# A change to a kernel

A Trainium2 kernel in Tile for eight cores. Each change is traced through the code before it is run; then its result is given, and at the end why.

## The inputs

From the reference program:

~~~python
kernel_name = 'mk_adj_resnorm_d2_adj_r2_18570c'
_drawn_inputs = setup_float32
def setup_float32(seed: int=0):
    np.random.seed(seed)
    _w = jnp.asarray
    def _rec_inputs():
        import jax
        import jax.numpy as jnp
        _gk = jax.random.key(0)
        x = -0.0005207 + 1.001 * jax.random.normal(jax.random.fold_in(_gk, 1), (4096, 128), jnp.float32)
        _a = jax.random.bernoulli(jax.random.fold_in(_gk, 2), 0.00390625, (4096, 4096))
        _a = jnp.logical_or(_a, jnp.swapaxes(_a, -1, -2))
        _a = jnp.logical_or(_a, jnp.eye(4096, dtype=bool))
        _af = _a.astype(jnp.float32)
        _af = _af * jax.random.uniform(jax.random.fold_in(_gk, 3), (4096, 4096), jnp.float32, 0.05, 5.41998)
        adj = _af
        return (x, adj)
    x, adj = _rec_inputs()
    def _L0_gnn_setup():
        import jax, jax.numpy as jnp
        import numpy as np
        N = 4096
        C = 128
        key = jax.random.key(0)
        k1, k2, k3 = jax.random.split(key, 3)
        x = jax.random.normal(k1, (N, C), dtype=jnp.float32)
        evals = jax.random.uniform(k2, (N,), dtype=jnp.float32)
        evecs = jax.random.normal(k3, (N, N), dtype=jnp.float32)
        t = jnp.ones((1,), dtype=jnp.float32)
        return {'x': x, 'evals': evals, 'evecs': evecs, 't': t}
    _L0_gnn_all = _L0_gnn_setup()
    _L0_gnn_in = {k: v for k, v in _L0_gnn_all.items() if k in ('evals', 't')}
    del _L0_gnn_all
    def _L1_gnn_setup():
        import jax, jax.numpy as jnp
        import numpy as np
        key = jax.random.key(0)
        k1, k2, k3, k4 = jax.random.split(key, 4)
        N, H = (4096, 128)
        inputs = jax.random.normal(k1, (N, H), dtype=jnp.float32)
        adj = jax.random.uniform(k2, (N, N), dtype=jnp.float32)
        W = jax.random.normal(k3, (H, H), dtype=jnp.float32)
        b = jax.random.normal(k4, (H,), dtype=jnpp.float32) if False else jax.random.normal(k4, (H,), dtype=jnp.float32)
        return {'inputs': inputs, 'adj': adj, 'W': W, 'b': b}
    _L1_gnn_all = _L1_gnn_setup()
    _L1_gnn_in = {k: v for k, v in _L1_gnn_all.items() if k in ('W', 'b')}
    del _L1_gnn_all
    return {'x': x, 'adj': adj, 'L0_gnn_evals': _L0_gnn_in['evals'], 'L0_gnn_t': _L0_gnn_in['t'], 'L1_gnn_W': _L1_gnn_in['W'], 'L1_gnn_b': _L1_gnn_in['b']}
def setup_float32(seed=0):
    import zlib
    import numpy as np
    out = dict(_drawn_inputs(seed))
    spreads = {}
    factors = {}
    for name, (base, spread) in spreads.items():
        noise = np.random.default_rng([zlib.crc32(name.encode()), seed]).standard_normal(out[name].shape)
        drawn = base * np.exp(spread * noise) if base else spread * noise
        out[name] = jnp.asarray(drawn.astype(out[name].dtype))
    for name, factor in factors.items():
        out[name] = (out[name] * factor).astype(out[name].dtype)
    return out
def setup_inputs():
    return {k: jnp.asarray(v).astype(jnp.bfloat16) for k, v in setup_float32(0).items()}
~~~

## The kernel

This version passes the check below.

~~~python
import concourse.bass as bass
from concourse import mybir
from concourse.libnrt import PhysicalAddress, logical_to_physical_core_id
from concourse.replica_groups import get_dma_mask_from_physical
G = [list(range(8))]
WIDTH = [64, 64, 64, 32, 32]
START = [0, 64, 0, 64, 96]
BF = mybir.dt.bfloat16
F32 = mybir.dt.float32
F32R = mybir.dt.float32r
ALU = mybir.AluOpType
ACTF = mybir.ActivationFunctionType
ENG = mybir.EngineType
def input_shard_spec():
    return {
        "adj": (None, ("core_a", "core_b", "hbm")),
        "L0_gnn_evals": (("core_a", "core_b", "hbm"),),
    }
def common(phys, src):
    mask = 0xFFFF
    for dst in phys:
        mask &= get_dma_mask_from_physical(src, dst)
    return mask
def split(mask, n):
    bits = [1 << e for e in range(16) if mask >> e & 1]
    return [sum(bits[k::n]) for k in range(n)]
def kernel(tc, ins, outs):
    nc = tc.nc
    with (
        tc.sbuf_pool(name="sb", bufs=1) as sb,
        tc.psum_pool(name="pmm", bufs=4) as pmm,
        tc.psum_pool(name="prd", bufs=4) as prd,
    ):
        r1 = [sb.tile([128, 9, 129], BF, name=f"r1_{i}") for i in range(4)]
        r2 = [sb.tile([128, 8, 2, w], BF, name=f"r2_{i}") for i, w in enumerate(WIDTH)]
        og = [sb.tile([64, 8, 2, 128], BF, name=f"og_{i}") for i in range(4)]
        xa = [sb.tile([128, 4 - q, 512], BF, name=f"xa{q}") for q in range(2)]
        outs_all = [t[:] for t in xa] + [t[:, 0:8, :] for t in r1] + [t[:] for t in r2 + og]
        with tc.collective(replica_groups=G, shared_outs=outs_all, sems=15) as cc:
            with tc.manual_schedule(engines={ENG.PE, ENG.SP, ENG.Pool, ENG.DVE, ENG.Activation}):
                body(nc, tc, cc, sb, pmm, prd, xa, r1, r2, og, ins, outs[0])
def body(nc, tc, cc, sb, pmm, prd, xa, r1, r2, og, ins, out):
    x, adj, ev, t_in = ins["x"], ins["adj"], ins["L0_gnn_evals"], ins["L0_gnn_t"]
    W, b = ins["L1_gnn_W"], ins["L1_gnn_b"]
    ones = sb.tile([128, 128], BF, name="ones")
    ident = sb.tile([128, 128], BF, name="ident")
    ident32 = sb.tile([128, 128], F32R, name="ident32")
    nc.vector.memset(ones[:], 1.0)
    x0 = sb.tile([128, 512], BF, name="x0")
    xo = [sb.tile([128, 512], BF, name=f"xo{q}") for q in range(2)]
    A = [sb.tile([128, 4, 512], BF, name=f"A{j}") for j in range(8)]
    queued = []
    def after(load, earlier):
        info = mybir.DependencyInfo(mybir.DependencyClass.Sync, mybir.DependencyReason.DATA)
        tc.add_manual_dep(load.ins, earlier.ins.name, info, reason="pace the loads")
    def paced(load):
        if len(queued) > 3:
            after(load, queued[-4])
        queued.append(load)
    def load_a(j, i0, i1, eng):
        paced(
            eng.dma_start(
                out=A[j][:, i0:i1, :],
                in_=adj[j * 512 : (j + 1) * 512, :].rearrange("(p i) k -> p i k", p=128)[:, i0:i1, :],
            )
        )
    def x_rows(j, p0, p1):
        return x[j * 512 : (j + 1) * 512, :].rearrange("(p i) c -> p (i c)", p=128)[p0:p1, :]
    def share(s):
        late = [[(5, 0, 64), (5, 64, 96)], [(5, 96, 128), (6, 0, 64)], [(6, 64, 128), (7, 0, 32)], [(7, 32, 64), (7, 64, 128)]]
        return [[(1 + s, 0, 128)], late[s]]
    ev_sb = sb.tile([128, 4], BF, name="ev_sb")
    t_sb = sb.tile([128, 1], BF, name="t_sb")
    def load_share(s, q, eng, earlier=None):
        for j, p0, p1 in share(s)[q]:
            load = eng.dma_start(out=xo[q][p0:p1, :], in_=x_rows(j, p0, p1))
            if earlier is not None:
                after(load, earlier)
    first_load = nc.sync.dma_start(out=x0[:], in_=x_rows(0, 0, 128))
    for arm in tc.SwitchCoreId([ENG.Activation], n=256):
        load_share(arm.logical % 4, 0, nc.scalar)
    queued += [first_load, first_load]
    load_a(0, 0, 2, nc.sync)
    load_a(0, 2, 4, nc.sync)
    for j in range(1, 8):
        if j == 3:
            for arm in tc.SwitchCoreId([ENG.Activation], n=256):
                load_share(arm.logical % 4, 1, nc.scalar, queued[3])
            nc.scalar.dma_start(out=ev_sb[:], in_=ev[:].rearrange("(p k) -> p k", p=128))
            nc.scalar.dma_start(out=t_sb[:], in_=t_in[:].unsqueeze(0).to_broadcast([128, 1]))
        load_a(j, 0, 2, nc.sync)
        if j < 7:
            load_a(j, 2, 4, nc.sync)
        else:
            load_a(j, 2, 3, nc.sync)
            load_a(j, 3, 4, nc.sync)
    nc.gpsimd.affine_select(
        out=ident[:], in_=ones[:], compare_op=ALU.is_equal, fill=0.0, base=0,
        pattern=[[-1, 128]], channel_multiplier=1,
    )
    nc.gpsimd.tensor_copy(ident32[:], ident[:])
    def x_of(j):
        return x0 if j == 0 else xa[(j - 1) // 4][:, (j - 1) % 4, :]
    pairs = {i: sb.tile([128, 5, 129], BF, name=f"pairs{i}") for i in (2, 3)}
    def own(i):
        return pairs[i][:, 4, :] if i in pairs else r1[i][:, 8, :]
    def send_x(q):
        for arm in tc.SwitchCoreId([ENG.Pool], n=256):
            node, rank = arm.node_id_4, arm.logical % 8
            first = rank // 4 * 4
            phys = [
                logical_to_physical_core_id(arm.logical - rank + first + r, node, trn_type="TRN2") for r in range(4)
            ]
            addr = [PhysicalAddress.from_phys(p, node_id=node) for p in phys]
            masks = [common(phys, p) for p in phys]
            sem = cc.sems[13 + q]
            for j, p0, p1 in share(rank - first)[q]:
                cc.remote_dma_fused(
                    [
                        bass.RemoteDMATransfer(
                            dma_engine_mask=masks[rank - first], srcs=[xo[q][p0:p1, :]],
                            dsts=[
                                bass.Dst(xa[q][p0:p1, (j - 1) % 4, :], rid=d.rid, pnc=d.pnc, write_sem=sem.sem)
                                for d in addr
                            ],
                        )
                    ]
                )
            sent = sum(m.bit_count() * len(share(r)[q]) for r, m in enumerate(masks))
            cc.wait_inc(sem, sent, acquire=[xa[q][:]])
            if q == 1:
                for i in range(4):
                    nc.gpsimd.tensor_copy(own(i)[:, 0:128], x_of(rank)[:, i * 128 : (i + 1) * 128])
    send_x(0)
    W_sb = sb.tile([128, 128], BF, name="W_sb")
    b_sb = sb.tile([128, 128], BF, name="b_sb")
    nc.sync.dma_start(out=W_sb[:], in_=W[:, :])
    nc.sync.dma_start(out=b_sb[:], in_=b[:].unsqueeze(0).to_broadcast([128, 128]))
    nt = sb.tile([128, 1], F32, name="nt")
    coef = sb.tile([128, 4], F32, name="coef")
    st1 = [sb.tile([128, 2, 6], F32, name=f"sta{i}") for i in range(4)]
    st2 = [sb.tile([128, 2, 6], F32, name=f"stb{i}") for i in range(4)]
    for st in st1 + st2:
        nc.vector.memset(st[:, 1, :], 0.0)
        nc.vector.memset(st[:, 1, 2:3], 128e-5)
    mhalf = sb.tile([128, 1], F32, name="mhalf")
    nc.vector.memset(mhalf[:], -0.5)
    for i in range(4):
        nc.vector.memset(own(i)[:, 128:129], 1.0)
    AT = [sb.tile([128, 4, 2, 4, 128, 2], BF, name=f"AT{j}") for j in range(2)]
    y = [sb.tile([128, 129], BF, name=f"y{k}") for k in range(4)]
    for k in range(4):
        nc.vector.memset(y[k][:, 128:129], 1.0)
    warm = pmm.tile([128, 128], F32, name="mm")
    for _ in range(29):
        nc.tensor.matmul(warm[:], lhsT=ones[:], rhs=ones[:], start=True, stop=True)
    xs = [prd.tile([128, 512], F32, name="rd") for _ in range(4)]
    def p1(j, i):
        Av = A[j][:].rearrange("p i (q four) -> p i four q", four=4)
        for kt in range(4):
            nc.tensor.matmul(
                xs[kt][:, 0:128], lhsT=Av[:, i, kt, :], rhs=x_of(j)[:, i * 128 : (i + 1) * 128],
                start=(j == 0 and i == 0), stop=(j == 7 and i == 3), skip_group_check=True,
            )
    def tpose(j, ih, eng):
        Av = A[j][:].bitcast(F32R).rearrange("p i (q h) -> p i h q", h=2)
        tp = pmm.tile([128, 2, 2, 128], F32R, name="mm")
        for i2 in range(2):
            for h in range(2):
                nc.tensor.transpose(tp[:, h, i2, :], Av[:, 2 * ih + i2, h, :], ident32[:])
        dst = AT[j // 4][:, j % 4, :, 2 * ih : 2 * ih + 2, :, :].rearrange("p h i n two -> p h (i n two)")
        src = tp[:].bitcast(BF).rearrange("p h i n -> p h (i n)")
        if eng == 0:
            nc.vector.tensor_copy(dst, src)
        else:
            nc.scalar.copy(dst, src)
    tpose(0, 0, 0)
    for j in range(8):
        if j == 1:
            send_x(1)
            tpose(1, 0, 0)
        for ih in range(2):
            p1(j, 2 * ih)
            if (j, ih) == (7, 1):
                break
            p1(j, 2 * ih + 1)
            if j < 7 and ih + j > 0 and (j, ih) != (1, 0):
                tpose(j, ih, ih)
        if j == 5:
            nc.vector.tensor_scalar(out=nt[:], in0=t_sb[:], scalar1=1e-8, scalar2=-1.0, op0=ALU.max, op1=ALU.mult)
            nc.scalar.activation(coef[:], ev_sb[:], ACTF.Exp, scale=nt[:, 0:1])
    p1(7, 3)
    for q in range(2):
        nc.vector.tensor_scalar(
            out=y[2 * q][:, 0:128], in0=xs[2 * q][:, 0:128], scalar1=coef[:, 2 * q : 2 * q + 1], scalar2=None, op0=ALU.mult
        )
        nc.scalar.activation(y[2 * q + 1][:, 0:128], xs[2 * q + 1][:, 0:128], ACTF.Copy, scale=coef[:, 2 * q + 1 : 2 * q + 2])
    tpose(7, 0, 0)
    tpose(7, 1, 1)
    s1 = [sb.tile([128, 8, 129], BF, name=f"s1_{i}") for i in range(4)]
    def p2(i, js):
        for j0, j1 in js:
            mp = pmm.tile([128, 3, 129], F32, name="mm")
            turns = [(j, kt) for j in range(j0, j1) for kt in range(4)]
            if (i, j0) == (0, 0):
                turns.sort(key=lambda t: t[1])
            for n, (j, kt) in enumerate(turns):
                nc.tensor.matmul(
                    mp[:, j - j0, :], lhsT=AT[j // 4][:, j % 4, kt // 2, i, :, kt % 2], rhs=y[kt][:],
                    start=(n == 0), stop=(kt == 3), skip_group_check=True,
                )
            nc.scalar.copy(s1[i][:, j0:j1, :], mp[:, 0 : j1 - j0, :])
    sems = list(cc.sems)
    sem_n = [0]
    def send(dst, src, **kw):
        sem = sems[sem_n[0]]
        sem_n[0] += 1
        inc = cc.remote_dma_broadcast_einops(dst, src, remote_sem=sem, **kw)
        cc.wait_inc(sem, inc, acquire=[dst])
    def send1(i):
        send(r1[i][:, 0:8, :], s1[i][:], rearrange="R p S f -> S p R f")
    x1d = [sb.tile([128, 130], BF, name=f"x1_{i}") for i in range(4)]
    xd = [sb.tile([128, 130], BF, name=f"xd_{i}") for i in range(4)]
    x1 = [t[:, 0:128] for t in x1d]
    xr = [t[:, 0:128] for t in xd]
    dn = [t[:, 128:130].bitcast(F32) for t in xd]
    rdeg = [sb.tile([128, 1], F32, name=f"rdeg{i}") for i in range(4)]
    ddeg = [sb.tile([128, 128], BF, name=f"ddeg{i}") for i in range(4)]
    def red1_dve(i):
        v = sb.tile([128, 129], F32, name=f"v{i}")
        parts = r1[i]
        if i in pairs:
            parts = pairs[i]
            nc.vector.tensor_tensor(out=parts[:, 0:4, :], in0=r1[i][:, 0:4, :], in1=r1[i][:, 4:8, :], op=ALU.add)
        nc.vector.tensor_reduce(
            out=v[:], in_=parts[:].rearrange("p r c -> p c r"), axis=mybir.AxisListType.X, op=ALU.add
        )
        return v
    mva = [sb.tile([128, 2], F32, name=f"mva{i}") for i in range(4)]
    nmean = sb.tile([128, 1], F32, name="nmean")
    rsa = [sb.tile([128, 1], F32, name=f"rsa{i}") for i in range(4)]
    def ln1_stats(i, v):
        nc.vector.bn_stats(out=st1[i][:, 0, :], in_=v[:, 0:128])
        nc.vector.tensor_copy(x1d[i][:, 128:130].bitcast(F32), v[:, 128:129])
        nc.vector.bn_aggr(out=mva[i][:], in_=st1[i][:].rearrange("p g s -> p (g s)"))
        nc.gpsimd.tensor_tensor(out=rsa[i][:], in0=mva[i][:, 1:2], in1=mhalf[:], op=ALU.pow)
        if i == 2:
            nc.vector.tensor_scalar(out=nmean[:], in0=mva[i][:, 0:1], scalar1=-1.0, scalar2=None, op0=ALU.mult)
            nc.scalar.activation(v[:, 0:128], v[:, 0:128], ACTF.Identity, bias=nmean[:, 0:1])
    def ln1_apply(i, v):
        if i == 2:
            nc.scalar.activation(x1[i], v[:, 0:128], ACTF.Copy, scale=rsa[i][:, 0:1])
        else:
            nc.vector.tensor_scalar(
                out=x1[i], in0=v[:, 0:128], scalar1=mva[i][:, 0:1], scalar2=rsa[i][:, 0:1],
                op0=ALU.subtract, op1=ALU.mult,
            )
        for k, (w, n0) in enumerate(zip(WIDTH, START)):
            if i // 2 == k // 2 or (i // 2, k) == (1, 4):
                d0 = i % 2 * w + (64 if k == 4 else 0)
                nc.sync.dma_start(out=xd[min(k, 3)][d0 : d0 + w, :], in_=x1d[i][n0 : n0 + w, :])
    def add_identity(kts):
        for arm in tc.SwitchCoreId([ENG.Pool], n=256):
            rank = arm.logical % 8
            for kt in kts:
                diag = AT[rank // 4][:, rank % 4, kt // 2, kt, :, kt % 2]
                nc.gpsimd.tensor_tensor(out=diag, in0=diag, in1=ident[:], op=ALU.add)
    H = [(0, 3), (3, 6), (6, 8)]
    p2(0, H)
    send1(0)
    p2(1, H)
    send1(1)
    p2(2, H)
    v0 = red1_dve(0)
    ln1_stats(0, v0)
    send1(2)
    add_identity([0, 1, 2])
    v1 = red1_dve(1)
    p2(3, [(0, 3), (3, 5), (5, 7), (7, 8)])
    ln1_apply(0, v0)
    ln1_stats(1, v1)
    send1(3)
    add_identity([3])
    v2 = red1_dve(2)
    ln1_apply(1, v1)
    acc = {}
    s2 = [sb.tile([128, 8, 2, w], BF, name=f"s2_{i}") for i, w in enumerate(WIDTH)]
    def moving(i, h, kt):
        ih, n0 = i // 2 if i < 3 else 1, START[i]
        return AT[h][:, :, kt // 2, 2 * ih : 2 * ih + 2, n0 : n0 + WIDTH[i], kt % 2]
    def p3(i, kts):
        if i not in acc:
            pool, name = (prd, "rd") if i == 0 else (pmm, "mm")
            acc[i] = [pool.tile([128, 4, 2, 64], F32, name=name) for _ in range(2)]
        for h in range(2):
            for kt in kts:
                nc.tensor.matmul(
                    acc[i][h][:], lhsT=x1[kt], rhs=moving(i, h, kt), start=(kt == 0), stop=(kt == 3)
                )
    def fin3(i):
        nc.vector.tensor_copy(s2[i][:, 0:4, :, :], acc[i][0][:])
        nc.scalar.copy(s2[i][:, 4:8, :, :], acc[i][1][:])
        send(r2[i][:], s2[i][:], rearrange="R p S i f -> S p R i f")
    acc3 = [None]
    def p3_fill(turns):
        if acc3[0] is None:
            acc3[0] = prd.tile([128, 8, 2, 32], F32, name="rd")
        for kt, h in turns:
            nc.tensor.matmul(
                acc3[0][:, 4 * h : 4 * h + 4, :, :], lhsT=x1[kt], rhs=moving(3, h, kt),
                start=(kt == 0 and h == 0), stop=(kt == 3), skip_group_check=True,
            )
        if turns[-1] == (3, 1):
            nc.scalar.copy(s2[3][:], acc3[0][:])
            send(r2[3][:], s2[3][:], rearrange="R p S i f -> S p R i f")
    def p3_last(i, j0, j1):
        a = pmm.tile([128, j1 - j0, 2, 32], F32, name="mm")
        h = j0 // 4
        for kt in range(4):
            nc.tensor.matmul(
                a[:], lhsT=x1[kt], rhs=moving(i, h, kt)[:, j0 - 4 * h : j1 - 4 * h], start=(kt == 0), stop=(kt == 3)
            )
        (nc.vector.tensor_copy if j1 == 6 else nc.scalar.copy)(s2[i][:, j0:j1, :, :], a[:])
        if j1 == 8:
            send(r2[i][:], s2[i][:], rearrange="R p S i f -> S p R i f")
    rs = [sb.tile([128, 4, 128], BF, name=f"rs{i}") for i in range(2)]
    def red2(i):
        flat = r2[i][:].rearrange("p r i f -> p r (i f)")
        nc.vector.tensor_tensor(out=rs[i][:], in0=flat[:, 0:4, :], in1=flat[:, 4:8, :], op=ALU.add)
    def dprep(i):
        nc.vector.reciprocal(out=rdeg[i][:], in_=dn[i])
        if i == 2:
            nc.vector.tensor_scalar(out=rdeg[i][:], in0=rdeg[i][:], scalar1=-1.0, scalar2=None, op0=ALU.mult)
        if i < 3:
            nc.gpsimd.tensor_scalar(out=ddeg[i][:], in0=ident[:], scalar1=dn[i], scalar2=None, op0=ALU.mult)
        else:
            nc.scalar.activation(ddeg[i][:], ident[:], ACTF.Copy, scale=dn[i])
    for i in range(3):
        p3(i, [0])
    ln1_stats(2, v2)
    for i in range(3):
        p3(i, [1])
    ln1_apply(2, v2)
    v3 = red1_dve(3)
    ln1_stats(3, v3)
    for i in range(3):
        p3(i, [2])
    dprep(0)
    ln1_apply(3, v3)
    p3_fill([(0, 0)])
    for i in range(3):
        p3(i, [3])
        if i == 0:
            dprep(1)
        fin3(i)
    dprep(2)
    p3_fill([(0, 1)] + [(kt, h) for kt in range(1, 4) for h in range(2)])
    p3_last(4, 0, 4)
    def half(t, i):
        return t[min(i, 3)][(64 if i == 4 else 0) : (64 if i == 3 else 128)]
    o = [sb.tile([128, 128], BF, name=f"o{i}") for i in range(4)]
    hs = [sb.tile([128, 128], BF, name=f"h{i}") for i in range(4)]
    mvb = [sb.tile([128, 2], F32, name=f"mvb{i}") for i in range(4)]
    rsb = [sb.tile([128, 1], F32, name=f"rsb{i}") for i in range(4)]
    def zmm(i):
        z = pmm.tile([128, 128], F32, name="mm")
        z = half([z] * 4, i)
        part = rs[i][:] if i < 2 else r2[i][:].rearrange("p r i f -> p r (i f)")
        n = part.shape[1]
        if i == 4:
            nc.tensor.matmul(z, lhsT=ddeg[3][:, 64:128], rhs=b_sb[:], start=True, stop=False)
        for r in range(n):
            nc.tensor.matmul(
                z, lhsT=part[:, r, :], rhs=W_sb[:], start=(i < 4 and r == 0), stop=(i == 4 and r == n - 1)
            )
        if i < 4:
            nc.tensor.matmul(z, lhsT=ddeg[i][:, 0 : 2 * WIDTH[i]], rhs=b_sb[:], start=False, stop=True)
        nc.scalar.activation(half(hs, i), z, ACTF.Tanh, scale=half(rdeg, i))
    def add(i):
        nc.vector.tensor_tensor(
            out=half(hs, i), in0=half(hs, i), in1=half(xd, i)[:, 0:128], op=ALU.subtract if i == 2 else ALU.add
        )
    def bn(i):
        nc.vector.bn_stats(out=half(st2, i)[:, 0, :], in_=half(hs, i))
    def aggr(i):
        nc.vector.bn_aggr(out=half(mvb, i), in_=half(st2, i).rearrange("p g s -> p (g s)"))
    def rstd(i):
        nc.gpsimd.tensor_tensor(out=half(rsb, i), in0=half(mvb, i)[:, 1:2], in1=half([mhalf] * 4, i), op=ALU.pow)
    rows = out[:, :].rearrange("(r n ih i2) c -> ih n r i2 c", r=8, n=128, ih=2)
    def apply(i):
        if i == 2:
            nc.scalar.activation(hs[i][:], hs[i][:], ACTF.Identity, scale=-1.0, bias=mvb[i][:, 0:1])
            nc.scalar.activation(o[i][:], hs[i][:], ACTF.Copy, scale=rsb[i][:, 0:1])
            return
        nc.vector.tensor_scalar(
            out=o[i][:], in0=hs[i][:], scalar1=mvb[i][:, 0:1], scalar2=rsb[i][:], op0=ALU.subtract, op1=ALU.mult
        )
    def add34():
        nc.vector.tensor_tensor(out=hs[3][:], in0=hs[3][:], in1=xd[3][:, 0:128], op=ALU.add)
    def bn34():
        nc.vector.bn_stats(out=st2[3][:, 0, :], in_=hs[3][:])
    def aggr34():
        nc.vector.bn_aggr(out=mvb[3][:], in_=st2[3][:].rearrange("p g s -> p (g s)"))
        nc.gpsimd.tensor_tensor(out=rsb[3][:], in0=mvb[3][:, 1:2], in1=mhalf[:], op=ALU.pow)
    def apply34():
        nc.vector.tensor_scalar(
            out=o[3][:], in0=hs[3][:], scalar1=mvb[3][:, 0:1], scalar2=rsb[3][:], op0=ALU.subtract, op1=ALU.mult
        )
    red2(0)
    p3_last(4, 4, 6)
    zmm(0)
    red2(1)
    p3_last(4, 6, 8)
    add(0)
    bn(0)
    dprep(3)
    aggr(0)
    rstd(0)
    zmm(1)
    add(1)
    bn(1)
    apply(0)
    aggr(1)
    zmm(2)
    zmm(3)
    zmm(4)
    for arm in tc.SwitchCoreId([ENG.Pool, ENG.DVE, ENG.Activation], n=256):
        node, rank = arm.node_id_4, arm.logical % 8
        phys = [logical_to_physical_core_id(arm.logical - rank + r, node, trn_type="TRN2") for r in range(8)]
        root = PhysicalAddress.from_phys(phys[0], node_id=node)
        masks = [get_dma_mask_from_physical(p, phys[0]) for p in phys]
        def gather(i):
            sem = sems[9 + i]
            runs = [(q * 64, 64, 0, q) for q in range(2)] if i < 3 else [
                (64 * g + 32 * q, 32, 32 * g, q) for g in range(2) for q in range(2)
            ]
            cc.remote_dma_fused(
                [
                    bass.RemoteDMATransfer(
                        dma_engine_mask=mask, srcs=[o[i][p : p + w, :]],
                        dsts=[bass.Dst(og[i][n : n + w, rank, q, :], rid=root.rid, pnc=root.pnc, write_sem=sem.sem)],
                    )
                    for (p, w, n, q), mask in zip(runs, split(masks[rank], len(runs)))
                ]
            )
            if rank == 0:
                cc.wait_inc(sem, sum(m.bit_count() for m in masks), acquire=[og[i][:]])
        rstd(1)
        gather(0)
        add(2)
        bn(2)
        aggr(2)
        rstd(2)
        apply(1)
        gather(1)
        add34()
        bn34()
        aggr34()
        apply(2)
        gather(2)
        apply34()
        gather(3)
    for arm in tc.SwitchCoreId([ENG.SP, ENG.Activation], n=256):
        if arm.logical % 8 == 0:
            for i in range(4):
                for g in range(2):
                    n0 = START[i] + 32 * g
                    (nc.scalar if g and i in (1, 2) else nc.sync).dma_start(out=rows[i // 2, n0 : n0 + 32], in_=og[i][32 * g : 32 * g + 32])
~~~

## The check

Each version is built for the chip and then run in the instruction-level simulator with its race detector on. The run must end, and the outputs must be finite and agree with the reference within bounds. A version can fail by a data race, a semaphore race, a deadlock, NaN or inf, wrong values, a read of memory that it has not written, or a refusal by the build. The simulator fills memory that was never written with NaN and refuses most reads of bytes that still belong to an earlier tile. Tile gives a tile its slot at its first write; tiles of one tag take their slots in the order in which the code first writes them, while other ready work may be reordered; a deadlock over slots is found when the kernel is built. The race detector takes semaphore waits and drains, with what follows from them, as order. Queue order serves between TensorE's matmuls and transposes, except in the row-tile case below; on another engine it does not order a compute instruction's write after an earlier compute instruction's read, whatever the distance. It also counts as data races, when nothing orders them, two engines on one PSUM bank and 32-partition quadrant, reads included; two matmuls from different row tiles of one tiling mode into one bank and quadrant; and two Pool instructions in which different Q7 cores both read or both write the same 16 partitions, the cores being counted from each operand's start partition. A wait on an engine's compute instruction covers its earlier compute instructions. Most reads of SBUF or PSUM bytes last written under another tensor's name are refused, padding included.

## Change 1, to the kernel above

~~~diff
--- before.py
+++ after.py
@@ -256,9 +256,14 @@
                 op0=ALU.subtract, op1=ALU.mult,
             )
         for k, (w, n0) in enumerate(zip(WIDTH, START)):
-            if i // 2 == k // 2 or (i // 2, k) == (1, 4):
-                d0 = i % 2 * w + (64 if k == 4 else 0)
-                nc.sync.dma_start(out=xd[min(k, 3)][d0 : d0 + w, :], in_=x1d[i][n0 : n0 + w, :])
+            if i // 2 == k // 2 and k < 3:
+                d0 = i % 2 * w
+                nc.sync.dma_start(out=xd[k][d0 : d0 + w, :], in_=x1d[i][n0 : n0 + w, :])
+            elif (i // 2, k) == (1, 3):
+                nc.sync.dma_start(
+                    out=xd[3][:].rearrange("(g two n) c -> g two n c", g=2, two=2)[:, i % 2],
+                    in_=x1d[i][64:128, :].rearrange("(g n) c -> g n c", g=2),
+                )
     def add_identity(kts):
         for arm in tc.SwitchCoreId([ENG.Pool], n=256):
             rank = arm.logical % 8
@@ -462,7 +467,8 @@
         gather(3)
     for arm in tc.SwitchCoreId([ENG.SP, ENG.Activation], n=256):
         if arm.logical % 8 == 0:
-            for i in range(4):
+            nc.sync.dma_start(out=rows[0, 0:64], in_=og[0][:])
+            for i in range(1, 4):
                 for g in range(2):
                     n0 = START[i] + 32 * g
                     (nc.scalar if g and i in (1, 2) else nc.sync).dma_start(out=rows[i // 2, n0 : n0 + 32], in_=og[i][32 * g : 32 * g + 32])
~~~

### Trace

1. The diff, in order.
 - Hunk 1a, `ln1_apply`: the copies for k < 3 keep one `nc.sync.dma_start` each, from `x1d[i]` to `xd[k]`, with `d0 = i % 2 * w`.
 - Hunk 1b, `ln1_apply`: for i = 2 and 3, the two copies for k = 3 and k = 4 into `xd[3]` become one DMA. Both of its SBUF operands are rearranged to three dims, g, n, c.
 - Hunk 2, the tail: for i = 0 the two 32-row stores of `og[0]` become one 64-row store from the SP queue. The loop now starts at i = 1.
 - No pool tag, PSUM bank, hand-named semaphore or tile shape changes.

2. Hunk 1a by hand. `WIDTH = [64, 64, 64, 32, 32]`, `START = [0, 64, 0, 64, 96]`.
 - i = 0: k = 0 gives `xd[0][0:64]` from `x1d[0][0:64]`; k = 1 gives `xd[1][0:64]` from `x1d[0][64:128]`.
 - i = 1: the same two destinations at 64:128.
 - i = 2: k = 2 gives `xd[2][0:64]` from `x1d[2][0:64]`.
 - i = 3: `xd[2][64:128]`.
 The old condition gave these same copies for k < 3. Every operand is a plain slice whose partitions lie in dim 0, so this part is unchanged.

3. Hunk 1b, first as index arithmetic. Is the intended mapping the old one? Old, i = 2: k = 3 wrote `xd[3][0:32]` from `x1d[2][64:96]`; k = 4, with d0 = 64, wrote `xd[3][64:96]` from `x1d[2][96:128]`. Old, i = 3: `xd[3][32:64]` from 64:96 and `xd[3][96:128]` from 96:128. In the new form `(g two n)` with g = 2 and two = 2 gives n = 32, so `[:, i % 2]` names row 64g + 32(i % 2) + n. The source names row 64 + 32g + n. For i = 2: g = 0 is 0:32 from 64:96, g = 1 is 64:96 from 96:128. For i = 3: 32:64 and 96:128. Read as logical row numbers the mapping is exact, and the shapes [2, 32, 130] agree on both sides.

4. Hunk 1b as an access pattern. One row of `xd[3]` or `x1d[i]` is 130 bf16 elements, 260 bytes. In [step, count] form:
 - destination, i = 2: start partition 0, [[64 rows, 2], [1 row, 32], [1, 130]];
 - destination, i = 3: the same, from partition 32;
 - source: start partition 64, [[32 rows, 2], [1 row, 32], [1, 130]].
 The middle dim of both steps one whole row. On the source g and n could be merged, since 32 rows times 2 is contiguous. On the destination they cannot: 64 is not 32. As written above, then, a later dim of an SBUF operand steps partitions.

5. Does a DMA queue honour that dim? The Trainium skill's DMA page (Bandwidth & Descriptors) has a rule for an SBUF-side pattern whose non-leading dim steps whole partitions: it builds and runs but mis-addresses, because the DGE takes the partition from dim 0 only and applies later steps inside that partition's row. The exemption there is a destination walked through a DGE shape register; nothing in the printed call asks for one. `nc.sync.dma_start` is a plain HWDGE copy.

6. Following that rule for i = 2. With dim 0 as the only partition dim, the source touches partitions 64 and 96, and on each it walks 32 blocks of 260 bytes, 8320 bytes from the start of the row. The tile holds 260 bytes per partition, so block n = 0 is inside `x1d[2]` and blocks 1 to 31 lie in padding or in whatever follows it. The destination touches partitions 0 and 64 and writes 8320 bytes on each, past the 260 of `xd[3]`. For i = 3 the destination partitions are 32 and 96. So at most rows 0, 32, 64 and 96 of `xd[3]` get a value, and the other 124 rows stay unwritten.

7. Who reads those bytes? The first consumer after the DMA would be `dprep(3)`: `nc.vector.reciprocal(out=rdeg[i][:], in_=dn[i])`, with `dn[3]` a view of `xd[3][:, 128:130]` over all 128 partitions. Then `add34` reads `xd[3][:, 0:128]`. No other instruction writes `xd[3]`, so either would meet unwritten bytes. Earlier still, the DMA for i = 2 itself reads past `x1d[2]`, into padding or bytes under other tensors' names. The source overrun therefore comes first, at the first trip that takes the `elif` branch.

8. Could the source be merged while the destination is not? Then the source read would be sound and the overrun would be the destination's write alone. The unwritten rows of step 7 would still be read by `dprep(3)`. Both roads end in a read of bytes that were not written under that name, or in an access past the tensor. A machine that resolves the flat row index instead would give step 3's exact mapping. The printed lines do not show how the builder canonicalizes the pattern; a refusal at build is also conceivable.

9. Hunk 2. `rows` is `ih n r i2 c`, so `rows[0, 0:64]` is [64, 8, 2, 128], the shape of `og[0]`, whose partitions stay in dim 0. The old pair wrote rows 0:32 and 32:64, both on SP since i = 0 is not in (1, 2). The union is the same. i2 and c are contiguous in DRAM, so runs are 256 elements and 64 × 8 = 512 of them, far under 65,535 per engine. The data is covered by `cc.wait_inc(sem, ..., acquire=[og[i][:]])` on rank 0. i = 1 to 3 are untouched. This hunk closes.

10. Order around hunk 1b. The two DMAs (i = 2, i = 3) name disjoint rows of `xd[3]`, and Tile tracks `x1d[i]` from `ln1_stats` and `ln1_apply` into the DMA, so no race is intended here.

11. Weighing. Hunks 1a and 2 carry the same data as before. Hunk 1b puts a partition step in a later dim of an SBUF DMA operand, which the rule reads as a walk along one partition. On that rule it happens on every schedule, and the earliest symptom is a read outside `x1d[2]`, with unwritten rows of `xd[3]` behind it. The forecast is a refused read, with a build refusal next, and a pass if the flat index is honoured.

Verdict before the run: it reads memory that it has not written, or goes out of bounds (chance of passing: 25 in 100).

### Result

The version read memory that it had not written, or went out of bounds.

~~~text
concourse.bass_interp.WorkerFailure: Worker process crashed during simulation: 1 (exit code 1), 2 (exit code 1), 3 (exit code 1), 4 (exit code 1), 5 (exit code 1), 6 (exit code 1), 7 (exit code 1), 8 (exit code 1)
Worker 1 raised ValueError: x1_2_3556: access pattern [[4160, 2], [1, 4160]] at element offset 8320, with 2-byte elements, spans bytes [0, 8320) of each partition, counted from the tensor's first byte there, but the tensor's bytes there are [0, 260). On trn2 a run past the end does not wrap into the next partition: it lands on whatever is allocated after the tensor in the same one. Keep the access inside the tensor, or allocate one tensor that covers the whole range
(The other workers' errors are in this exception's `raised`, and on stderr.)
~~~

## Why change 1 failed

Another version passed the same check. Against the failing version:

~~~diff
--- before.py
+++ after.py
@@ -88,6 +88,9 @@
                 load_share(arm.logical % 4, 1, nc.scalar, queued[3])
             nc.scalar.dma_start(out=ev_sb[:], in_=ev[:].rearrange("(p k) -> p k", p=128))
             nc.scalar.dma_start(out=t_sb[:], in_=t_in[:].unsqueeze(0).to_broadcast([128, 1]))
+        if j in (3, 4, 5):
+            load_a(j, 0, 4, nc.sync)
+            continue
         load_a(j, 0, 2, nc.sync)
         if j < 7:
             load_a(j, 2, 4, nc.sync)
@@ -256,14 +259,9 @@
                 op0=ALU.subtract, op1=ALU.mult,
             )
         for k, (w, n0) in enumerate(zip(WIDTH, START)):
-            if i // 2 == k // 2 and k < 3:
-                d0 = i % 2 * w
-                nc.sync.dma_start(out=xd[k][d0 : d0 + w, :], in_=x1d[i][n0 : n0 + w, :])
-            elif (i // 2, k) == (1, 3):
-                nc.sync.dma_start(
-                    out=xd[3][:].rearrange("(g two n) c -> g two n c", g=2, two=2)[:, i % 2],
-                    in_=x1d[i][64:128, :].rearrange("(g n) c -> g n c", g=2),
-                )
+            if i // 2 == k // 2 or (i // 2, k) == (1, 4):
+                d0 = i % 2 * w + (64 if k == 4 else 0)
+                nc.sync.dma_start(out=xd[min(k, 3)][d0 : d0 + w, :], in_=x1d[i][n0 : n0 + w, :])
     def add_identity(kts):
         for arm in tc.SwitchCoreId([ENG.Pool], n=256):
             rank = arm.logical % 8
@@ -467,8 +465,7 @@
         gather(3)
     for arm in tc.SwitchCoreId([ENG.SP, ENG.Activation], n=256):
         if arm.logical % 8 == 0:
-            nc.sync.dma_start(out=rows[0, 0:64], in_=og[0][:])
-            for i in range(1, 4):
+            for i in range(4):
                 for g in range(2):
                     n0 = START[i] + 32 * g
                     (nc.scalar if g and i in (1, 2) else nc.sync).dma_start(out=rows[i // 2, n0 : n0 + 32], in_=og[i][32 * g : 32 * g + 32])
~~~

In `ln1_apply`, the branch `elif (i // 2, k) == (1, 3)` copies from `x1d[i][64:128, :].rearrange("(g n) c -> g n c", g=2)`. A row of `x1d[i]` holds 130 bf16 elements, 260 bytes. Splitting the partitions leaves g in dim 0 with a step of 32 × 130 = 4160 elements. The 32 rows of 130 become one run of 4160, which the message prints as `[[4160, 2], [1, 4160]]` at offset 8320 = 64 × 130. Only dim 0 names partitions, so the DMA walks 4160 × 2 = 8320 bytes on each of partitions 64 and 96, while the tensor has bytes [0, 260) there. `x1_2` is the i = 2 trip, the first that takes the branch.

The rule is in the message and on the Trainium skill's DMA page: the partition comes from dim 0, and a run past the end does not wrap into the next partition. That page measured this on trn2, so a chip would move wrong bytes as well.

The repair restores `d0 = i % 2 * w + (64 if k == 4 else 0)` and one plain slice copy per k, with every partition in dim 0. That cures the fault. The destination's overrun and the unwritten rows of `xd[3]` were not run; the passing version has neither, as its four copies fill rows 0:32, 64:96, 32:64 and 96:128.

The trace in hindsight. Steps 5 and 6 decided the case: dim 0 alone names partitions, so the source takes 32 × 260 = 8320 bytes on partitions 64 and 96 against a row of 260, exactly the message's span. The 124 unwritten rows also recount: only rows 0, 64, 32 and 96 would be hit, though no run reached that.

The result settles step 8's doubts. g and n were not merged on the source; n and c were, so the printed pattern is a run of 4160 elements and not a separate dim of row steps, with the same bytes. Nor did the build refuse: the error came "during simulation". Step 8's alternatives were guesses about the builder and were marked so. The destination's overrun in step 6 stays not run.

To carry over. When a change merges SBUF copies by a rearrange that splits the partition axis, write out the [step, count] pattern and check that dim 0 alone covers every partition, and that the remaining dims fit in one row of the tensor.
